# A change to a kernel

A Trainium2 kernel in Tile for eight cores. Each change is traced through the code before it is run; then its result is given, and at the end why.

## The inputs

From the reference program:

~~~python
kernel_name = 'mk_seq_preln_d2_jaxref_r8_c6674a'
~~~

The reference program's inputs, by name, type and shape, before any split over the cores:

~~~text
L0_attn_x: bfloat16 [32, 256, 128]
L0_attn_Wkqv: bfloat16 [16, 128, 264]
L0_attn_bkqv: bfloat16 [16, 264]
L0_attn_Wp: bfloat16 [128, 128]
L0_attn_bp: bfloat16 [128]
L0_ffn_gate_w: bfloat16 [16, 128]
L0_ffn_e_bias: bfloat16 [16]
L0_ffn_gate_proj: bfloat16 [16, 64, 128]
L0_ffn_up_proj: bfloat16 [16, 64, 128]
L0_ffn_down_proj: bfloat16 [16, 128, 64]
L0_ffn_shared_gate_w: bfloat16 [64, 128]
L0_ffn_shared_up_w: bfloat16 [64, 128]
L0_ffn_shared_down_w: bfloat16 [128, 64]
L1_attn_wq: bfloat16 [128, 128]
L1_attn_wk: bfloat16 [128, 128]
L1_attn_wv: bfloat16 [128, 128]
L1_attn_wo: bfloat16 [128, 128]
L1_ffn_w1: bfloat16 [128, 512]
L1_ffn_b1: bfloat16 [512]
L1_ffn_w2: bfloat16 [512, 128]
L1_ffn_b2: bfloat16 [128]
~~~

## The kernel

This version passes the check below. Parts that the changes do not touch are left out, as marked.

~~~python
import math
from concourse import mybir
import concourse.bass as bass
dt = mybir.dt
A = mybir.AluOpType
AF = mybir.ActivationFunctionType
AX = mybir.AxisListType
BF = dt.bfloat16
F32 = dt.float32
NB = 4
NT = 2
H = 16
def input_shard_spec():
    return {"L0_attn_x": (("core_a", "core_b", "hbm"), None, None)}
def kernel(tc, ins, outs):
    nc = tc.nc
    V, S, G, T = nc.vector, nc.scalar, nc.gpsimd, nc.tensor
    out = outs[0]
    from contextlib import ExitStack
    with ExitStack() as es:
        es.enter_context(nc.allow_low_precision(reason="bf16 operands"))
        wp = es.enter_context(tc.sbuf_pool(name="w", bufs=1))
        sb = es.enter_context(tc.sbuf_pool(name="sb", bufs=2))
        ps = es.enter_context(tc.psum_pool(name="ps", bufs=1))
        def big(name="big"):
            return ps.tile([128, 1024], F32, name=name, tag="big", bufs=2)
        def qs(name="qs", dtype=F32):
            return ps.tile([128, 512 if dtype == F32 else 1024], dtype, name=name, tag="qs", bufs=2)
        def sm(name="sm", dtype=F32):
            return ps.tile([128, 512 if dtype == F32 else 1024], dtype, name=name, tag="sm", bufs=1)
        def acc(name="acc"):
            return ps.tile([128, 512], F32, name=name, tag="acc", bufs=1)
        nc.scalar.preload_act_table_set("exp_and_others")
        x0 = wp.tile([128, NB, NT, 128], BF, name="x0")
        xin = ins["L0_attn_x"].rearrange("b (p t) d -> p b t d", t=NT)
        wkqv = sb.tile([128, H, 264], BF, name="wkqv", tag="hp", bufs=2)
# ... lines 37 to 39 left out
        bq = wp.tile([16, 264], BF, name="bq")
# ... lines 41 to 45 left out
        bvr = wp.tile([1, 144], BF, name="bvr")
# ... lines 47 to 49 left out
        wpj = wp.tile([128, 128], BF, name="wpj")
        nc.sync.dma_start(out=wpj[:], in_=ins["L0_attn_Wp"][:, :])
        bpr = wp.tile([1, 128], BF, name="bpr")
        nc.sync.dma_start(out=bpr[:], in_=ins["L0_attn_bp"][:].unsqueeze(0))
        gwn = wp.tile([16, 128], BF, name="gwn")
        nc.sync.dma_start(out=gwn[:], in_=ins["L0_ffn_gate_w"][:, :])
        b1r = wp.tile([1, 512], BF, name="b1r")
        nc.sync.dma_start(out=b1r[:], in_=ins["L1_ffn_b1"][:].unsqueeze(0))
        ebr = wp.tile([128, 16], BF, name="ebr")
        nc.sync.dma_start(out=ebr[:], in_=ins["L0_ffn_e_bias"][:].unsqueeze(0).to_broadcast([128, 16]))
        gpn = sb.tile([128, 8, 128], BF, name="gpn", tag="zc", bufs=5)
        nc.sync.dma_start(out=gpn[:], in_=ins["L0_ffn_gate_proj"].rearrange("(a e) i h -> (e i) a h", e=2))
        upn = sb.tile([128, 8, 128], BF, name="upn", tag="zc", bufs=5)
        nc.sync.dma_start(out=upn[:], in_=ins["L0_ffn_up_proj"].rearrange("(a e) i h -> (e i) a h", e=2))
        dpn = sb.tile([128, 16, 64], BF, name="dpn", tag="zc", bufs=5)
        nc.sync.dma_start(out=dpn[:], in_=ins["L0_ffn_down_proj"].rearrange("e h i -> h e i"))
        sgu = wp.tile([128, 128], BF, name="sgu")
        nc.sync.dma_start(out=sgu[0:64], in_=ins["L0_ffn_shared_gate_w"][:, :])
        nc.sync.dma_start(out=sgu[64:128], in_=ins["L0_ffn_shared_up_w"][:, :])
        sdn = wp.tile([128, 64], BF, name="sdn")
        nc.sync.dma_start(out=sdn[:], in_=ins["L0_ffn_shared_down_w"][:, :])
        wl1 = wp.tile([128, 4, 128], BF, name="wl1")
        for i, n in enumerate(("wq", "wk", "wv", "wo")):
            nc.sync.dma_start(out=wl1[:, i], in_=ins["L1_attn_" + n][:, :])
        w1 = wp.tile([128, 512], BF, name="w1")
        nc.sync.dma_start(out=w1[:], in_=ins["L1_ffn_w1"][:, :])
        w2 = wp.tile([128, 4, 128], BF, name="w2")
        nc.sync.dma_start(out=w2[:], in_=ins["L1_ffn_w2"].rearrange("(c p) d -> p c d", p=128))
        b2r = wp.tile([1, 128], BF, name="b2r")
        nc.sync.dma_start(out=b2r[:], in_=ins["L1_ffn_b2"][:].unsqueeze(0))
        ident = wp.tile([128, 128], BF, name="ident")
# ... lines 81 to 83 left out
        ones = wp.tile([1, 256], BF, name="ones")
        G.memset(ones[:], 1.0)
        mhalf = wp.tile([128, 2], F32, name="mhalf")
        G.memset(mhalf[:], -0.5)
        epsb = wp.tile([128, 1], F32, name="epsb")
        V.memset(epsb[:], 1e-5)
        warm = wp.tile([128, 512], BF, name="warm")
# ... lines 91 to 96 left out
        def act_last(i):
            lastact[0] = i
        def after(f, kind):
            if kind not in fence:
                fence[kind] = lastact[0]
            if fence[kind] is None:
                return f()
            with tc.issue_after(fence[kind].ins):
                return f()
        def ln_stats(xt, b0, nb):
            st = sb.tile([128, nb, NT, 6], F32, name="st", bufs=4)
            mv = sb.tile([128, nb, NT, 2], F32, name="mv", bufs=4)
            for b in range(nb):
                for t in range(NT):
                    V.bn_stats(st[:, b, t], xt[:, b0 + b, t])
            for b in range(nb):
                for t in range(NT):
                    V.bn_aggr(mv[:, b, t], st[:, b, t])
            return mv
        def rstd_act(rs, var):
            after(lambda: S.activation(rs, var, AF.Sqrt, bias=epsb[:]), "sqrt")
            V.reciprocal(rs, rs)
        def rstd_pool(mv):
            rs = sb.tile([128, NT], F32, name="rs", bufs=4)
            V.tensor_scalar(rs[:], mv[:, 0, :, 1], 1e-5, None, A.add)
            G.tensor_tensor(rs[:], rs[:], mhalf[:], A.pow)
            return rs
        def ln_apply(xt, b, mv, rs, xT, neng, ceng, pt, natural=False):
            xh = sb.tile([128, NT, 128], BF, name="xh", bufs=3)
            if neng in ("act", "mix"):
                nb_ = sb.tile([128, NT], F32, name="nb_", bufs=3)
                V.scalar_tensor_tensor(nb_[:], mv[:, :, 0], -1.0, rs, A.mult, A.mult)
            for t in range(NT):
                if neng == "act" or (neng == "mix" and t):
                    S.activation(xh[:, t], xt[:, b, t], AF.Identity, bias=nb_[:, t:t + 1], scale=rs[:, t:t + 1])
                else:
                    (V if neng == "mix" else neng).tensor_scalar(xh[:, t], xt[:, b, t], mv[:, t, 0:1], rs[:, t:t + 1], A.subtract, A.mult)
            for t in range(NT):
                T.transpose(pt[:, 128 * t:128 * t + 128], xh[:, t], ident[:])
            dst, src = xT[:, 256 * b:256 * b + 256], pt[:, 0:256]
            if natural:
                dst, src = dst.rearrange("p (i t) -> p t i", t=NT), src.rearrange("p (t i) -> p t i", t=NT)
            (S.copy if ceng == "act" else V.tensor_copy)(dst, src)
        def layernorm_T(xt, b, xT, neng=None, ceng="dve"):
            mv = ln_stats(xt, b, 1)
            if ceng == "act":
                rs = sb.tile([128, NT], F32, name="rs", bufs=4)
                rstd_act(rs[:], mv[:, 0, :, 1])
            else:
                rs = rstd_pool(mv)
            ln_apply(xt, b, mv[:, 0], rs[:], xT, neng or V, ceng, sm("pt", BF))
        x1T = wp.tile([128, 1024], BF, name="x1T")
        for b0 in (0, 2):
            mv = ln_stats(x0, b0, 2)
            rs = sb.tile([128, 2, NT], F32, name="rs0")
            V.tensor_scalar(rs[:], mv[:, :, :, 1], 1e-5, None, A.add)
            powi = G.tensor_tensor(rs[:], rs[:], mhalf[:].unsqueeze(2).to_broadcast([128, 2, NT]), A.pow)
            for b in (b0, b0 + 1):
                ln_apply(x0, b, mv[:, b - b0], rs[:, b - b0], x1T, V, "act", qs("pt0", BF), natural=True)
        mh = wp.tile([128, H, 128], BF, name="mh")
        qb = wp.tile([128, H], F32, name="qb")
        bqT = wp.tile([128, H], BF, name="bqT")
# ... lines 159 to 161 left out
        def prep_m(g):
            pw = big("pw")
            pwb = pw[:].bitcast(BF)
            for j in range(4):
# ... lines 166 to 168 left out
            wT = sb.tile([128, 4, 2, 128], BF, name="wT", tag="sq", bufs=2)
            wTg = wT[:].rearrange("p a s d -> p (a s d)")
            V.tensor_copy(wTg, pwb[:, 0:1024])
            pm = big("pm")
            for j in range(4):
                h = 4 * g + j
# ... lines 175 to 180 left out
        wv0 = wp.tile([128, 144], BF, name="wv0")
        def prep_v():
            V.tensor_copy(wv0[:, 0:128].rearrange("p (h e) -> p h e", e=8), wkqv[:, :, 256:264])
            V.tensor_copy(wv0[:, 128:144], qb[:])
        ebl = wp.tile([128, NB, NT, H], F32, name="ebl")
        rsum = wp.tile([128, NB * NT], F32, name="rsum")
        va = wp.tile([128, NB, NT, H, 9], BF, name="va")
        lrec = wp.tile([128, NB, NT, H], F32, name="lrec")
        x1 = wp.tile([128, NB, NT, 128], F32, name="x1")
        x2T = wp.tile([128, 1024], BF, name="x2T")
        scale = 1.0 / math.sqrt(128.0)
        def l0_v(b, safe=False):
            pv = qs("pv")
            p3 = pv[:, 0:288].rearrange("p (t c) -> p t c", t=NT)
            for t in range(NT):
                tok = slice(256 * b + 128 * t, 256 * b + 128 * t + 128)
                T.matmul(p3[:, t], lhsT=x1T[:, tok], rhs=wv0[:], start=True, stop=False)
                T.matmul(p3[:, t], lhsT=ones[:, 0:128], rhs=bvr[:], start=False, stop=True)
            pvv = p3[:, :, 0:128].rearrange("p t (h e) -> p t h e", e=8)
            if safe:
                V.tensor_copy(va[:, b, :, :, 0:8], pvv)
                G.memset(va[:, b, :, :, 8:9], 1.0)
            else:
                S.activation(ebl[:, b], p3[:, :, 128:144], AF.Exp, scale=scale)
                V.tensor_tensor(va[:, b, :, :, 0:8], pvv, ebl[:, b].unsqueeze(3).to_broadcast([128, NT, H, 8]), A.mult)
                G.tensor_copy(va[:, b, :, :, 8:9], ebl[:, b].unsqueeze(3))
        qTs = {}
        def l0_q(b, g, safe=False):
            if g == 0:
                qTs[b] = sb.tile([128, H, 256], BF, name="qT", tag="qT", bufs=2)
            qT = qTs[b]
            for k in range(2):
                h0 = 4 * g + 2 * k
                pq = qs("pq")
                for j in range(2):
                    T.matmul(pq[:, 256 * j:256 * j + 256], lhsT=mh[:, h0 + j], rhs=x1T[:, 256 * b:256 * b + 256])
                if safe:
                    V.tensor_tensor(qT[:, h0:h0 + 2], pq[:].rearrange("p (j n) -> p j n", j=2),
                                    qb[:, h0:h0 + 2].unsqueeze(2).to_broadcast([128, 2, 256]), A.add)
                else:
                    (S.copy if g % 2 == 1 and k == 1 else V.tensor_copy)(qT[:, h0:h0 + 2].rearrange("p j n -> p (j n)"), pq[:])
        def l0_attention(b, hook=None):
            qT = qTs[b]
            p0 = sb.tile([128, H, 256], BF, name="p0", tag="hp", bufs=2)
            p1 = sb.tile([128, H, 128], BF, name="p1", tag="zc", bufs=5)
            po = acc("po")
            exp = lambda f: f()
            def av(hs):
                for h in hs:
                    T.matmul(po[:, 9 * h:9 * h + 9], lhsT=p0[:, h, 0:128], rhs=va[:, b, 0, h], start=(h == 0), stop=False)
                    o = 144 + 9 * h
                    T.matmul(po[:, o:o + 9], lhsT=p0[:, h, 128:256], rhs=va[:, b, 0, h], start=False, stop=False)
                    T.matmul(po[:, o:o + 9], lhsT=p1[:, h], rhs=va[:, b, 1, h], start=False, stop=(h == H - 1))
            for g in range(4):
                pS = big("pS")
                for k in range(2):
                    h0 = 4 * g + 2 * k
                    T.matmul(pS[:, 512 * k:512 * k + 512], lhsT=x1T[:, 256 * b:256 * b + 128], rhs=qT[:, h0:h0 + 2, :])
                act_last(exp(lambda: S.activation(p0[:, 4 * g:4 * g + 4].rearrange("p a n -> p (a n)"), pS[:], AF.Exp, scale=scale)))
                G.affine_select(p0[:, 4 * g:4 * g + 4, 0:128], p0[:, 4 * g:4 * g + 4, 0:128],
                                pattern=[[0, 4], [1, 128]], compare_op=A.is_ge, fill=0.0, base=0, channel_multiplier=-1)
                if g % 2 == 1:
                    h0 = 4 * (g - 1)
                    pS = big("pS1")
                    for k in range(2):
                        T.matmul(pS[:, 512 * k:512 * k + 512], lhsT=x1T[:, 256 * b + 128:256 * b + 256],
                                 rhs=qT[:, h0 + 4 * k:h0 + 4 * k + 4, 128:256])
                    act_last(exp(lambda: S.activation(p1[:, h0:h0 + 8].rearrange("p a n -> p (a n)"), pS[:], AF.Exp, scale=scale)))
                    G.affine_select(p1[:, h0:h0 + 8], p1[:, h0:h0 + 8],
                                    pattern=[[0, 8], [1, 128]], compare_op=A.is_ge, fill=0.0, base=0, channel_multiplier=-1)
                if hook is not None:
                    hook(g)
                if b + 1 < NB:
                    if g == 2:
                        l0_v(b + 1)
                    l0_q(b + 1, g)
                if g == 2:
                    av(range(0, 8))
            av(range(8, 16))
            l0_finish(b, po)
        def l0_finish(b, po):
            po4 = po[:, 0:288].rearrange("p (a e) -> p a e", e=9)
            lr = lrec[:, b].rearrange("p t h -> p (t h)")
            V.reciprocal(lr, po4[:, :, 8])
            sa = sb.tile([128, NT, 128], BF, name="sa")
            V.tensor_tensor(sa[:].rearrange("p t (h e) -> p (t h) e", e=8), po4[:, :, 0:8],
                            lr.unsqueeze(2).to_broadcast([128, 32, 8]), A.mult)
            proj_residual(sa, b, wpj, bpr, x0, x1, natural=True)
            layernorm_T(x1, b, x2T, V)
        def proj_residual(sa, b, w, brow, xi, xo, natural=False):
            pt = sm("ptp", BF)
            for t in range(NT):
                T.transpose(pt[:, 128 * t:128 * t + 128], sa[:, t], ident[:])
            saT = sb.tile([128, 256], BF, name="saT")
            V.tensor_copy(saT[:], pt[:, 0:256])
            pp = sm("pp")
            for t in range(NT):
                o = pp[:, 128 * t:128 * t + 128]
                T.matmul(o, lhsT=saT[:, t:256:2] if natural else saT[:, 128 * t:128 * t + 128], rhs=w, start=True, stop=brow is None)
                if brow is not None:
                    T.matmul(o, lhsT=ones[:, 0:128], rhs=brow[:], start=False, stop=True)
            V.tensor_tensor(xo[:, b].rearrange("p t d -> p (t d)"), xi[:, b].rearrange("p t d -> p (t d)"), pp[:, 0:256], A.add)
        tri4 = wp.tile([128, 4, 4], dt.uint32, name="tri4")
        V.memset(tri4[:], 0)
        for g in range(1, 4):
            V.memset(tri4[:, g, 0:g], 1)
        eb5 = wp.tile([128, 16], F32, name="eb5")
        V.tensor_scalar(eb5[:], ebr[:], 0.5, None, A.add)
        zfill = wp.tile([128, 16], F32, name="zfill")
        for e in range(16):
            V.memset(zfill[:, e:e + 1], -1e-30 * (e + 1))
        selp = wp.tile([128, 8, 2, 64], BF, name="selp")
# ... lines 293 to 296 left out
        bdm = wp.tile([128, 4, 9], F32, name="bdm")
# ... lines 298 to 300 left out
        wTt = wp.tile([128, 1024], BF, name="wTt")
        with tc.issue_after(powi.ins):
            G.memset(wTt[:], 0.0)
        gwT = wp.tile([128, 16], BF, name="gwT")
        def router(c, safe=False):
            NT = 4
# ... lines 307 to 309 left out
            sc = sb.tile([128, NT, 16], F32, name="sc")
            f = lambda a: a[:].rearrange("p t e -> p (t e)")
            ch = sb.tile([128, NT, 16], F32, name="ch")
            if safe:
                S.activation(f(sc), pl[:, 0:64], AF.Exp, scale=-1.0)
                V.tensor_scalar(f(sc), f(sc), 1.0, None, A.add)
                V.reciprocal(f(sc), f(sc))
                V.tensor_tensor(ch[:], sc[:], ebr[:].unsqueeze(1).to_broadcast([128, NT, 16]), A.add)
            else:
                S.activation(f(sc), pl[:, 0:64], AF.Tanh, scale=0.5)
                V.scalar_tensor_tensor(ch[:], sc[:], 0.5, eb5[:].unsqueeze(1).to_broadcast([128, NT, 16]), A.mult, A.add)
            c4 = ch[:].rearrange("p t (g j k) -> p (t g) j k", j=2, k=2)
            hi = sb.tile([128, 16, 2], F32, name="hi")
            pr2 = sb.tile([128, 16, 2], F32, name="lo")
            V.tensor_tensor(hi[:], c4[:, :, :, 0], c4[:, :, :, 1], A.max)
            V.tensor_tensor(pr2[:], c4[:, :, :, 0], c4[:, :, :, 1], A.add)
            t1 = sb.tile([128, 2, 16], F32, name="t1")
            V.tensor_tensor(t1[:, 0], hi[:, :, 0], hi[:, :, 1], A.add)
            V.tensor_tensor(t1[:, 1], pr2[:, :, 0], pr2[:, :, 1], A.max)
            gs = sb.tile([128, NT, 4], F32, name="gs")
            V.tensor_tensor(gs[:].rearrange("p t g -> p (t g)"), t1[:, 0], t1[:, 1], A.max)
            if not safe:
                V.tensor_scalar(f(sc), f(sc), 0.5, 0.5, A.mult, A.add)
            cm = sb.tile([128, NT, 4, 4], F32, name="cm")
            ce = sb.tile([128, NT, 4, 4], F32, name="ce")
# ... lines 335 to 341 left out
            rk = sb.tile([128, NT, 4], F32, name="rk")
            V.tensor_reduce(rk[:].rearrange("p t g -> p (t g)"), cm[:].rearrange("p t g k -> p (t g) k"), AX.X, A.add)
            tp = sb.tile([128, NT, 16], F32, name="tp")
            V.tensor_copy(tp[:], zfill[:].unsqueeze(1).to_broadcast([128, NT, 16]))
            gmf = sb.tile([128, NT, 16], dt.uint32, name="gmf")
            V.tensor_scalar(gmf[:].rearrange("p t (g k) -> p (t g) k", k=4),
                            rk[:].rearrange("p t g -> p (t g)").unsqueeze(2).to_broadcast([128, 16, 4]), 2.0, None, A.is_lt)
            V.copy_predicated(f(tp), f(gmf), f(ch))
            m8 = sb.tile([128, NT, 8], F32, name="m8")
# ... lines 351 to 353 left out
            q8 = sb.tile([128, NT, 16], F32, name="q8")
            for t in range(NT):
                V.match_replace(out=q8[:, t], in_to_replace=m8[:, t], in_values=tp[:, t], imm_value=1e30)
            wr = sb.tile([128, NT, 16], F32, name="wr")
            V.scalar_tensor_tensor(f(wr), f(q8), 1e29, f(sc), A.is_ge, A.mult)
            V.tensor_reduce(rsum[:, 4 * c:4 * c + 4], wr[:], AX.X, A.add)
            sm_ = sb.tile([128, NT], F32, name="sm_")
            V.tensor_scalar(sm_[:], rsum[:, 4 * c:4 * c + 4], 1e-20, 1.0 / 2.5, A.add, A.mult)
            V.reciprocal(sm_[:], sm_[:])
            wb = sb.tile([128, NT, 16], BF, name="wb")
# ... lines 364 to 369 left out
        guT = wp.tile([128, 2, 8, 128], BF, name="guT")
        sguT = wp.tile([128, 128], BF, name="sguT")
        dT = wp.tile([128, 8, 128], BF, name="dT")
        sdT = wp.tile([64, 128], BF, name="sdT")
        wl1T = wp.tile([128, 4, 128], BF, name="wl1T")
        def prep_router():
            pt = sm("ptg", BF)
            T.transpose(pt[:, 0:16], gwn[:], ident[0:16, 0:16])
            V.tensor_copy(gwT[:], pt[:, 0:16])
        def prep_moe():
            for s, src in ((0, gpn), (1, upn)):
                pt = qs("ptm", BF)
                for a in range(8):
                    T.transpose(pt[:, 128 * a:128 * a + 128], src[:, a], ident[:])
                V.tensor_copy(guT[:, s].rearrange("p a d -> p (a d)"), pt[:])
            pt = qs("ptm", BF)
            for a in range(8):
                T.transpose(pt[:, 128 * a:128 * a + 128], dpn[:, 2 * a:2 * a + 2].rearrange("p e i -> p (e i)"), ident[:])
            V.tensor_copy(dT[:].rearrange("p a d -> p (a d)"), pt[:])
            pt = qs("ptm", BF)
            T.transpose(pt[:, 0:128], sgu[:], ident[:])
            T.transpose(pt[0:64, 128:256], sdn[:], ident[:])
            for i in range(4):
                T.transpose(pt[:, 256 + 128 * i:384 + 128 * i], wl1[:, i], ident[:])
            V.tensor_copy(sguT[:], pt[:, 0:128])
            V.tensor_copy(sdT[:], pt[0:64, 128:256])
            V.tensor_copy(wl1T[:].rearrange("p a d -> p (a d)"), pt[:, 256:768])
        x2 = wp.tile([128, NB, NT, 128], F32, name="x2")
        x3T = wp.tile([128, 1024], BF, name="x3T")
        hTs = {}
        def moe_up(c):
            tok = slice(512 * c, 512 * c + 512)
            hT = hTs[c] = sb.tile([128, 9, 512], BF, name="hT", tag="hp", bufs=2)
            for a in (8, 0, 1, 2, 3, 4, 5, 6, 7):
                pg = big("pg")
                n = 128 if a < 8 else 64
                if a < 8:
                    T.matmul(pg[:, 0:512], lhsT=guT[:, 0, a], rhs=x2T[:, tok])
                    T.matmul(pg[:, 512:1024], lhsT=guT[:, 1, a], rhs=x2T[:, tok])
                else:
                    T.matmul(pg[0:64, 0:512], lhsT=sguT[:, 0:64], rhs=x2T[:, tok])
                    T.matmul(pg[0:64, 512:1024], lhsT=sguT[:, 64:128], rhs=x2T[:, tok])
                sg = sb.tile([128, 512], BF, name="sg", bufs=4)
                act_last(after(lambda: S.activation(sg[0:n], pg[0:n, 0:512], AF.Silu), f"silu{c}"))
                V.tensor_tensor(hT[0:n, a], sg[0:n], pg[0:n, 512:1024], A.mult)
                yield
        def moe_down(c, offload):
            hT = hTs[c]
            tok = slice(512 * c, 512 * c + 512)
            for a in range(8):
                pw = qs("pwb")
                T.matmul(pw[:], lhsT=selp[:, a].rearrange("p j i -> p (j i)"), rhs=wTt[:, tok])
                if offload:
                    wb = sb.tile([128, 512], BF, name="wbs", tag="h1", bufs=4)
                    S.copy(wb[:], pw[:])
                    (G if a % 2 == 0 and a < 6 else V).tensor_tensor(hT[:, a], hT[:, a], wb[:], A.mult)
                else:
                    V.tensor_tensor(hT[:, a], hT[:, a], pw[:], A.mult)
                yield
            py = sm("py")
            for t in range(4):
                o = py[:, 128 * t:128 * t + 128]
                tt = slice(128 * t, 128 * t + 128)
                T.matmul(o, lhsT=hT[0:64, 8, tt], rhs=sdT[:], start=True, stop=False)
                for a in range(8):
                    T.matmul(o, lhsT=hT[:, a, tt], rhs=dT[:, a], start=False, stop=(a == 7))
                if t == 1:
                    yield
            b = 2 * c
            V.tensor_tensor(x2[:, b:b + 2].rearrange("p b t d -> p (b t d)"), x1[:, b:b + 2].rearrange("p b t d -> p (b t d)"), py[:], A.add)
            yield
            mv = ln_stats(x2, b, 2)
            rs = sb.tile([128, 2, NT], F32, name="rs2")
            if c == 0:
                V.tensor_scalar(rs[:], mv[:, :, :, 1], 1e-5, None, A.add)
                G.tensor_tensor(rs[:], rs[:], mhalf[:].unsqueeze(2).to_broadcast([128, 2, NT]), A.pow)
            else:
                rstd_act(rs[:], mv[:, :, :, 1])
            yield
            pt = sm("pt3", BF)
            for bb in range(2):
                xh = sb.tile([128, NT, 128], BF, name="xh", bufs=3)
                nb_ = sb.tile([128, NT], F32, name="nb_", bufs=3)
                V.scalar_tensor_tensor(nb_[:], mv[:, bb, :, 0], -1.0, rs[:, bb], A.mult, A.mult)
                for t in range(NT):
                    if t == 0:
                        V.tensor_scalar(xh[:, t], x2[:, b + bb, t], mv[:, bb, t, 0:1], rs[:, bb, t:t + 1], A.subtract, A.mult)
                    else:
                        S.activation(xh[:, t], x2[:, b + bb, t], AF.Identity, bias=nb_[:, t:t + 1], scale=rs[:, bb, t:t + 1])
                for t in range(NT):
                    o = 256 * bb + 128 * t
                    T.transpose(pt[:, o:o + 128], xh[:, t], ident[:])
            V.tensor_copy(x3T[:, tok], pt[:, 0:512])
            yield
        call = wp.tile([128, NB, NT, 32], F32, name="call")
        fq = [wp.tile([128, NT, 16, 32], BF, name=f"fq{i}") for i in range(2)]
        fk = [wp.tile([128, NT, 16, 32], BF, name=f"fk{i}") for i in range(2)]
# ... lines 467 to 475 left out
        v9 = wp.tile([128, NB, NT, H, 9], BF, name="v9")
        nv9 = wp.tile([128, NB, NT, H, 9], BF, name="nv9")
        with tc.issue_after(powi.ins):
            G.memset(v9[:, :, :, :, 8:9], 1.0)
        with tc.issue_after(powi.ins):
            G.memset(nv9[:, :, :, :, 8:9], -1.0)
        lrec1 = wp.tile([128, NB, NT, H], F32, name="lrec1")
        fqT = wp.tile([128, NB, 4, 256], BF, name="fqT")
        fkT = wp.tile([128, NB, 4, 256], BF, name="fkT")
        gbd = wp.tile([128, NB, 4, 36], BF, name="gbd")
        x3 = wp.tile([128, NB, NT, 128], F32, name="x3")
        x4T = wp.tile([128, 1024], BF, name="x4T")
        def l1_features_gen(b):
            Fq, Fk = fq[b % 2], fk[b % 2]
            pqkv = big("pqkv")
            p3 = pqkv[:].rearrange("p (t c) -> p t c", t=NT)
            for t in range(NT):
                T.matmul(p3[:, t, 0:384], lhsT=x3T[:, 256 * b + 128 * t:256 * b + 128 * t + 128],
                         rhs=wl1T[:, 0:3].rearrange("p a d -> p (a d)"))
            qkv = sb.tile([128, NT, 384], F32, name="qkv", bufs=2)
            S.copy(qkv[:], p3[:, :, 0:384])
            vv = qkv[:, :, 256:384].rearrange("p t (h e) -> p t h e", e=8)
            G.tensor_copy(v9[:, b, :, :, 0:8], vv)
            G.tensor_scalar(nv9[:, b, :, :, 0:8], vv, -1.0, 0.0, A.mult, A.add)
            sq = sb.tile([128, NT, 32, 8], F32, name="sq", tag="sq", bufs=2)
            G.tensor_tensor(sq[:].rearrange("p t h e -> p t (h e)"), qkv[:, :, 0:256], qkv[:, :, 0:256], A.mult)
            yield
            n2 = sb.tile([128, NT, 32], F32, name="n2")
            V.tensor_reduce(n2[:].rearrange("p t h -> p (t h)"), sq[:].rearrange("p t h e -> p (t h) e"), AX.X, A.add)
            c = call[:, b]
            V.tensor_scalar(c, n2[:], -1.0, 1.0, A.mult, A.add)
            al = sb.tile([128, NT, 32], F32, name="al")
            V.reciprocal(al[:], c)
            yield
            qh = sb.tile([128, NT, 32, 8], BF, name="qh")
            V.tensor_tensor(qh[:], qkv[:, :, 0:256].rearrange("p t (h e) -> p t h e", e=8),
                            al[:].unsqueeze(3).to_broadcast([128, NT, 32, 8]), A.mult)
            G.tensor_copy(Fq[:, :, :, 0:8], qh[:, :, 0:16])
            G.tensor_scalar(Fk[:, :, :, 0:8], qh[:, :, 16:32], -4.0, 0.0, A.mult, A.add)
            sq2 = sb.tile([128, NT, 32, 8], F32, name="sq2", tag="sq", bufs=2)
            S.activation(sq2[:].rearrange("p t h e -> p (t h e)"), qh[:].rearrange("p t h e -> p (t h e)"), AF.Square)
            V.tensor_reduce(n2[:].rearrange("p t h -> p (t h)"), sq2[:].rearrange("p t h e -> p (t h) e"), AX.X, A.add)
            yield
            aa = sb.tile([128, NT, 32, 2], F32, name="aa")
            V.tensor_tensor(aa[:, :, 0:16, 0], n2[:, :, 0:16], c[:, :, 0:16], A.mult)
            V.tensor_copy(aa[:, :, 0:16, 1], al[:, :, 0:16])
            V.scalar_tensor_tensor(aa[:, :, 16:32, 1], n2[:, :, 16:32], 2.0, c[:, :, 16:32], A.mult, A.mult)
            V.tensor_scalar(aa[:, :, 16:32, 0], al[:, :, 16:32], 2.0, None, A.mult)
            hb = sb.tile([128, NT, 32, 2], BF, name="hb")
            lb = sb.tile([128, NT, 32, 2], BF, name="lb")
# ... lines 526 to 531 left out
            G.tensor_copy(Fk[:, :, :, 10:14:3], lb[:, :, 16:32])
            for F, FT in ((Fq, fqT), (Fk, fkT)):
                yield
                pt = qs("ptf", BF)
                for g in range(4):
                    for t in range(NT):
                        T.transpose(pt[:, 256 * g + 128 * t:256 * g + 128 * t + 128],
                                    F[:, t, 4 * g:4 * g + 4].rearrange("p h r -> p (h r)"), ident[:])
                (V.tensor_copy if F is Fq else S.copy)(FT[:, b].rearrange("p g n -> p (g n)"), pt[:])
            yield
            pg = qs("pgb")
            for g in range(4):
                for t in range(NT):
                    T.matmul(pg[:, 36 * g:36 * g + 36], lhsT=Fk[:, t, 4 * g:4 * g + 4].rearrange("p h r -> p (h r)"),
                             rhs=v9[:, b, t, 4 * g:4 * g + 4].rearrange("p h e -> p (h e)"), start=(t == 0), stop=(t == 1))
            V.tensor_tensor(gbd[:, b], pg[:, 0:144].rearrange("p (g c) -> p g c", g=4),
                            bdm[:].rearrange("p j e -> p (j e)").unsqueeze(1).to_broadcast([128, 4, 36]), A.mult)
        unit = [0]
        def l1_attention(b, filler):
            po = acc("po1")
            for g in range(4):
                for t in range(NT):
                    T.matmul(po[:, 144 * t + 36 * g:144 * t + 36 * g + 36], lhsT=fqT[:, b, g, 128 * t:128 * t + 128],
                             rhs=gbd[:, b, g], start=(g == 0 and t == 0), stop=False)
            def av(hp, tT):
                for k in range(2):
                    h = 2 * hp + k
                    for t in range(NT):
                        for m in range(NT):
                            T.matmul(po[:, 144 * t + 9 * h:144 * t + 9 * h + 9], lhsT=tT[:, k, m, 128 * t:128 * t + 128],
                                     rhs=nv9[:, b, m, h], start=False, stop=(h == H - 1 and t == 1 and m == 1))
            pend = []
            for hp in range(8):
                pz = big("pz")
                for k in range(2):
                    h = 2 * hp + k
                    g, j = h // 4, h % 4
                    for m in range(NT):
                        T.matmul(pz[:, 512 * k + 256 * m:512 * k + 256 * m + 256],
                                 lhsT=fkT[32 * j:32 * j + 32, b, g, 128 * m:128 * m + 128],
                                 rhs=fqT[32 * j:32 * j + 32, b, g, :])
                tT = sb.tile([128, 2, NT, 256], BF, name="tT", bufs=5)
                tt = tT[:].rearrange("p h m n -> p (h m n)")
                u = unit[0]
                unit[0] += 1
                kind = (2, 0, 2, 0, 2, 0, 2, 1)[u % 8]
                if kind == 0:
                    z2 = sb.tile([128, 1024], F32, name="z2", tag="zc", bufs=5)
                    S.activation(z2[:], pz[:], AF.Square)
                    after(lambda: S.activation(tt, z2[:], AF.Sqrt, bias=neg1[:]), "sqrt")
                elif kind == 1:
                    u_ = sb.tile([128, 1024], BF, name="u_", bufs=2)
                    V.tensor_scalar(u_[:], pz[:], -1.0, 0.0, A.add, A.max)
                    y_ = sb.tile([128, 1024], BF, name="y_", bufs=1)
                    V.tensor_scalar(y_[:], u_[:], 2.0, None, A.add)
                    z2 = sb.tile([128, 1024], BF, name="z2", tag="zc", bufs=5)
                    V.tensor_tensor(z2[:], y_[:], u_[:], A.mult)
                    after(lambda: S.activation(tt, z2[:], AF.Sqrt, bias=tiny[:]), "sqrt")
                else:
                    z2 = sb.tile([128, 1024], F32, name="zc", tag="zc", bufs=5)
                    V.tensor_scalar(z2[:], pz[:], 1.0, None, A.max)
                    G.tensor_tensor(z2[:], z2[:], z2[:], A.mult)
                    after(lambda: S.activation(tt, z2[:], AF.Sqrt, bias=neg1[:]), "sqrt")
                pend.append((hp, tT))
                if len(pend) > 3:
                    av(*pend.pop(0))
                filler()
            for p in pend:
                av(*p)
            return l1_norm(b, po)
        def l1_norm(b, po):
            po4 = po[:, 0:288].rearrange("p (a e) -> p a e", e=9)
            lr = lrec1[:, b].rearrange("p t h -> p (t h)")
            V.reciprocal(lr, po4[:, :, 8])
            sa = sb.tile([128, NT, 128], BF, name="sa")
            V.tensor_tensor(sa[:].rearrange("p t (h e) -> p (t h) e", e=8), po4[:, :, 0:8],
                            lr.unsqueeze(2).to_broadcast([128, 32, 8]), A.mult)
            return sa
        def l1_post_gen(b, sa, dst):
            proj_residual(sa, b, wl1T[:, 3], None, x2, x3)
            yield
            layernorm_T(x3, b, x4T, "mix", "act")
            yield
            yield from ffn_gen(b, dst)
        neg1 = wp.tile([128, 1], F32, name="neg1")
        V.memset(neg1[:], -1.0 + 1e-6)
        tiny = wp.tile([128, 1], F32, name="tiny")
        V.memset(tiny[:], 1e-6)
        YW = NT * 128 + 1
        yo = wp.tile([128, NB, YW], BF, name="yo")
        with tc.issue_after(powi.ins):
            G.memset(yo[:, :, YW - 1:YW], 0.0)
        every = wp.tile([128, NB, 8, YW], BF, name="every")
        def ffn_gen(b, dst):
            tb = slice(256 * b, 256 * b + 256)
            rT = sb.tile([128, 4, 256], BF, name="rT")
            ph2 = [qs("ph"), qs("ph")]
            for c in range(4):
                o = ph2[c // 2][:, 256 * (c % 2):256 * (c % 2) + 256]
                T.matmul(o, lhsT=w1[:, 128 * c:128 * c + 128], rhs=x4T[:, tb], start=True, stop=False)
                T.matmul(o, lhsT=b1r[:, 128 * c:128 * c + 128], rhs=ones[:], start=False, stop=True)
            for c in range(2):
                r2 = rT[:, 2 * c:2 * c + 2].rearrange("p a n -> p (a n)")
                if c:
                    S.activation(r2, ph2[c][:], AF.Relu)
                else:
                    V.tensor_scalar(r2, ph2[c][:], 0.0, None, A.max)
            yield
            py = qs("py2")
            for t in range(NT):
                o = py[:, 128 * t:128 * t + 128]
                for c in range(4):
                    T.matmul(o, lhsT=rT[:, c, 128 * t:128 * t + 128], rhs=w2[:, c], start=(c == 0), stop=False)
                T.matmul(o, lhsT=ones[:, 0:128], rhs=b2r[:], start=False, stop=True)
            V.tensor_tensor(dst[:, b, 0:256], x3[:, b].rearrange("p t d -> p (t d)"), py[:, 0:256], A.add)
        onesq = wp.tile([128, 128], BF, name="onesq")
        with tc.issue_after(powi.ins):
            G.memset(onesq[:], 1.0)
        bad = wp.tile([128, 1], dt.int32, name="bad")
        def guard():
            okm = sb.tile([128, 1032], BF, name="okm", tag="sq", bufs=2)
            o = 0
            for src, n, tests in ((lrec[:].rearrange("p b t h -> p (b t h)"), 128, ((1e-20, A.is_ge), (1e20, A.is_le))),
                                  (ebl[:].rearrange("p b t h -> p (b t h)"), 128, ((1e-8, A.is_ge), (1e8, A.is_le))),
                                  (call[:].rearrange("p b t h -> p (b t h)"), 256, ((-1.0, A.is_le), (-1e6, A.is_ge))),
                                  (rsum[:], 8, ((1e-3, A.is_ge),))):
                for v, op in tests:
                    V.tensor_scalar(okm[:, o:o + n], src, v, 1.0, op, A.mult)
                    o += n
            pk = qs("pk")
            for i in range(3):
                T.matmul(pk[:, 0:344], lhsT=onesq[:], rhs=okm[:, 344 * i:344 * i + 344], start=(i == 0), stop=(i == 2))
            cnt = sb.tile([128, 1], F32, name="cnt")
            V.tensor_reduce(cnt[:], pk[:, 0:344], AX.X, A.add)
            V.tensor_scalar(yo[:, 2, YW - 1:YW], cnt[:], 128.0 * 1032.0 - 0.5, None, A.is_lt)
        def l0_safe(b):
            l0_v(b, True)
            for g in range(4):
                l0_q(b, g, True)
            qT = qTs[b]
            po = acc("po")
            for t in range(NT):
                for h in range(H):
                    pS = qs("pSs")
                    T.matmul(pS[:, 0:256], lhsT=qT[:, h, 128 * t:128 * t + 128], rhs=x1T[:, 256 * b:256 * b + 256])
                    s_ = sb.tile([128, 256], F32, name="s_", tag="sq", bufs=2)
# ... lines 678 to 680 left out
                    nm = sb.tile([128, 1], F32, name="nm")
                    V.tensor_reduce(nm[:], s_[:], AX.X, A.max)
                    V.tensor_scalar(nm[:], nm[:], -scale, None, A.mult)
                    pr = sb.tile([128, 256], BF, name="pr", tag="saT")
                    S.activation(pr[:], s_[:], AF.Exp, scale=scale, bias=nm[:])
                    av_rows(po, t, h, pr, va[:, b])
            l0_finish(b, po)
        def av_rows(po, t, h, pr, v):
            pt = sm("pts", BF)
            for m in range(NT):
                T.transpose(pt[:, 128 * m:128 * m + 128], pr[:, 128 * m:128 * m + 128], ident[:])
            pT = sb.tile([128, 256], BF, name="pT", tag="sa")
            V.tensor_copy(pT[:], pt[:, 0:256])
            o = 144 * t + 9 * h
            for m in range(NT):
                T.matmul(po[:, o:o + 9], lhsT=pT[:, 128 * m:128 * m + 128], rhs=v[:, m, h],
                         start=(t == 0 and h == 0 and m == 0), stop=(t == 1 and h == H - 1 and m == 1))
        def l1_safe(b, identf, selc):
# ... lines 699 to 704 left out
            n2 = sb.tile([128, NT, 32], F32, name="n2")
            c = sb.tile([128, NT, 32], F32, name="al")
            FT = []
            for k in range(2):
                F = sb.tile([128, NT, 16, 32], F32, name="Fs", tag="zc", bufs=5)
                V.memset(F[:].rearrange("p t h r -> p (t h r)"), 0.0)
                qk = p3[:, :, 128 * k:128 * k + 128].rearrange("p t (h e) -> p t h e", e=8)
                sq = sb.tile([128, NT, 16, 8], F32, name="sqs", tag="sq", bufs=2)
# ... lines 713 to 715 left out
                for t in range(NT):
                    V.tensor_reduce(n2[:, t, 16 * k:16 * k + 16], sq[:, t], AX.X, A.add)
                V.tensor_scalar(c[:, :, 16 * k:16 * k + 16], n_, -1.0, 1.0, A.mult, A.add)
                V.memset(F[:, :, :, 8 + (1 - k):9 + (1 - k)], 1.0)
                V.tensor_copy(F[:, :, :, 8 + k:9 + k], n_.unsqueeze(3))
                if k == 1:
                    V.tensor_scalar(F[:, :, :, 0:8], F[:, :, :, 0:8], -2.0, None, A.mult)
                    V.tensor_copy(F[:, :, :, 10:11], c[:, :, 16:32].unsqueeze(3))
                fT = sb.tile([128, 4, 256], F32, name="fTs", tag="zc", bufs=5)
                for g in range(4):
# ... lines 726 to 728 left out
                    S.copy(fT[:, g], pt[:, 0:256])
                FT.append(fT)
            fqs, fks = FT
            po = acc("po1")
            for t in range(NT):
                for h in range(H):
                    g, j = h // 4, h % 4
                    r = slice(32 * j, 32 * j + 32)
                    pz = qs("pzs")
                    T.matmul(pz[:, 0:256], lhsT=fqs[r, g, 128 * t:128 * t + 128], rhs=fks[r, g])
                    T.matmul(pz[:, 256:512], lhsT=selc[r], rhs=fks[r, g])
                    ds = sb.tile([128, 256], F32, name="ds", tag="sg", bufs=4)
                    V.tensor_scalar(ds[:], pz[:, 256:512], c[:, t, h:h + 1], 1e-6, A.mult, A.max)
                    V.reciprocal(ds[:], ds[:])
                    rs = sb.tile([128, 256], F32, name="rss", tag="h1", bufs=4)
                    V.tensor_tensor(ds[:], ds[:], pz[:, 0:256], A.mult)
                    V.tensor_scalar(ds[:], ds[:], 0.0, None, A.max)
                    S.activation(rs[:], ds[:], AF.Sqrt)
                    V.tensor_scalar(ds[:], ds[:], 1.0, None, A.add)
                    S.activation(ds[:], ds[:], AF.Sqrt)
                    V.tensor_tensor(rs[:], rs[:], ds[:], A.add)
                    nm = sb.tile([128, 1], F32, name="nm")
                    V.tensor_reduce(nm[:], rs[:], AX.X, A.min)
                    V.reciprocal(rs[:], rs[:])
                    V.tensor_scalar(rs[:], rs[:], nm[:], None, A.mult)
                    pr = sb.tile([128, 256], BF, name="pr", tag="saT")
                    V.tensor_tensor(pr[:], rs[:], rs[:], A.mult)
                    av_rows(po, t, h, pr, v9[:, b])
            return l1_norm(b, po)
        def fallback():
            identf = sb.tile([128, 128], F32, name="identf", tag="qh")
            V.tensor_copy(identf[:], ident[:])
            selc = sb.tile([128, 128], F32, name="selc", tag="qh")
            G.memset(selc[:], 0.0)
            for j in range(4):
                G.affine_select(selc[:], selc[:], pattern=[[0, 128]], compare_op=A.not_equal, fill=1.0,
                                base=-(32 * j + 10), channel_multiplier=1)
            for b in range(NB):
                l0_safe(b)
            for c in range(2):
                drain([router(c, True)])
                drain([moe_up(c)])
                drain([moe_down(c, False)])
            for b in range(NB):
                sa = l1_safe(b, identf[:], selc)
                drain([l1_post_gen(b, sa, yo)])
        fgen = {b: l1_features_gen(b) for b in range(NB)}
        def step(gens, n=1):
            def run():
                k = n
                while gens and k:
                    try:
                        next(gens[0])
                        k -= 1
                    except StopIteration:
                        gens.pop(0)
            return run
        def drain(gens):
            for g in gens:
                for _ in g:
                    pass
        def hook0(g):
            if g < 2:
                prep_m(g + 2)
                l0_q(0, g + 2)
            if g == 1:
                prep_v()
                l0_v(0)
                prep_router()
# ... lines 798 to 800 left out
        r = [router(0), router(1)]
        def weave(main, gens):
            fill = step(gens)
            for _ in main:
                fill()
            drain(gens)
        def hook3(g):
            if g == 2:
                drain([r[0]])
        for b in range(NB):
            l0_attention(b, {0: hook0, 3: hook3}.get(b))
            if b == 0:
                prep_moe()
            if b == 1:
                next(r[0])
        drain([moe_up(0)])
        next(r[1])
        drain([moe_down(0, True)])
        weave(moe_up(1), [fgen[0]])
        od = out.rearrange("(r b) (p t) d -> p b r (t d)", b=NB, t=NT)
        def send(cc, b):
            cc.remote_dma_broadcast_einops(every[:, b], yo[:, b], remote_sem=cc.sems[b], repeat="R p f -> S p R f")
        def receive(cc, b):
            cc.wait_inc(cc.sems[b], 16, acquire=[every[:, b]])
            nc.sync.dma_start(out=od[:, b], in_=every[:, b, :, 0:256])
        with tc.collective(replica_groups=[list(range(8))], shared_outs=[every[:]], sems=NB) as cc:
            post = []
            for b in range(NB):
                gens = post + [[r[1], moe_down(1, False), fgen[1]], [fgen[2]], [fgen[3]], []][b]
                sa = l1_attention(b, step(gens, 3 if b == 0 else 2))
                drain(gens)
                post = [l1_post_gen(b, sa, yo)]
                if b == 2:
                    guard()
                if b > 0:
                    send(cc, b - 1)
            drain(post)
            send(cc, NB - 1)
            for b in range(3):
                receive(cc, b)
            V.tensor_reduce(bad[:], every[:, 2, :, YW - 1], AX.X, A.max)
            flag = nc.values_load(bad[0:1, 0:1], min_val=0, max_val=1)
            receive(cc, 3)
        with tc.If(flag > 0):
            fence.update(silu0=None, silu1=None, sqrt=None, exp3=None)
            fallback()
            with tc.collective(replica_groups=[list(range(8))], shared_outs=[every[:]], sems=NB) as cc:
                for b in range(NB):
                    send(cc, b)
                for b in range(NB):
                    receive(cc, b)
~~~

## The check

Each version is built for the chip and then run in the instruction-level simulator with its race detector on. The run must end, and the outputs must be finite and agree with the reference within bounds. A version can fail by a data race, a semaphore race, a deadlock, NaN or inf, wrong values, a read of memory that it has not written, or a refusal by the build. The simulator fills memory that was never written with NaN and refuses most reads of bytes that still belong to an earlier tile. Tile gives a tile its slot at its first write; tiles of one tag take their slots in the order in which the code first writes them, while other ready work may be reordered; a deadlock over slots is found when the kernel is built.

## Change 1, to the kernel above

~~~diff
--- before.py
+++ after.py
@@ -219,6 +219,7 @@
                                     qb[:, h0:h0 + 2].unsqueeze(2).to_broadcast([128, 2, 256]), A.add)
                 else:
                     (S.copy if g % 2 == 1 and k == 1 else V.tensor_copy)(qT[:, h0:h0 + 2].rearrange("p j n -> p (j n)"), pq[:])
+        tails = []
         def l0_attention(b, hook=None):
             qT = qTs[b]
             p0 = sb.tile([128, H, 256], BF, name="p0", tag="hp", bufs=2)
@@ -250,14 +251,20 @@
                                     pattern=[[0, 8], [1, 128]], compare_op=A.is_ge, fill=0.0, base=0, channel_multiplier=-1)
                 if hook is not None:
                     hook(g)
+                if g == 1:
+                    for f in tails:
+                        f()
+                    tails.clear()
                 if b + 1 < NB:
                     if g == 2:
                         l0_v(b + 1)
                     l0_q(b + 1, g)
                 if g == 2:
                     av(range(0, 8))
-            av(range(8, 16))
-            l0_finish(b, po)
+            def tail():
+                av(range(8, 16))
+                l0_finish(b, po)
+            tails.append(tail)
         def l0_finish(b, po):
             po4 = po[:, 0:288].rearrange("p (a e) -> p a e", e=9)
             lr = lrec[:, b].rearrange("p t h -> p (t h)")
@@ -547,58 +554,53 @@
             V.tensor_tensor(gbd[:, b], pg[:, 0:144].rearrange("p (g c) -> p g c", g=4),
                             bdm[:].rearrange("p j e -> p (j e)").unsqueeze(1).to_broadcast([128, 4, 36]), A.mult)
         unit = [0]
-        def l1_attention(b, filler):
-            po = acc("po1")
-            for g in range(4):
+        def l1_unit(b, hp):
+            pz = big("pz")
+            for k in range(2):
+                h = 2 * hp + k
+                g, j = h // 4, h % 4
+                for m in range(NT):
+                    T.matmul(pz[:, 512 * k + 256 * m:512 * k + 256 * m + 256],
+                             lhsT=fkT[32 * j:32 * j + 32, b, g, 128 * m:128 * m + 128],
+                             rhs=fqT[32 * j:32 * j + 32, b, g, :])
+            tT = sb.tile([128, 2, NT, 256], BF, name="tT", bufs=5)
+            tt = tT[:].rearrange("p h m n -> p (h m n)")
+            u = unit[0]
+            unit[0] += 1
+            kind = (2, 0, 2, 0, 2, 0, 2, 1)[u % 8]
+            if kind == 0:
+                z2 = sb.tile([128, 1024], F32, name="z2", tag="zc", bufs=5)
+                S.activation(z2[:], pz[:], AF.Square)
+                after(lambda: S.activation(tt, z2[:], AF.Sqrt, bias=neg1[:]), "sqrt")
+            elif kind == 1:
+                u_ = sb.tile([128, 1024], BF, name="u_", bufs=2)
+                V.tensor_scalar(u_[:], pz[:], -1.0, 0.0, A.add, A.max)
+                y_ = sb.tile([128, 1024], BF, name="y_", bufs=1)
+                V.tensor_scalar(y_[:], u_[:], 2.0, None, A.add)
+                z2 = sb.tile([128, 1024], BF, name="z2", tag="zc", bufs=5)
+                V.tensor_tensor(z2[:], y_[:], u_[:], A.mult)
+                after(lambda: S.activation(tt, z2[:], AF.Sqrt, bias=tiny[:]), "sqrt")
+            else:
+                z2 = sb.tile([128, 1024], F32, name="zc", tag="zc", bufs=5)
+                V.tensor_scalar(z2[:], pz[:], 1.0, None, A.max)
+                G.tensor_tensor(z2[:], z2[:], z2[:], A.mult)
+                after(lambda: S.activation(tt, z2[:], AF.Sqrt, bias=neg1[:]), "sqrt")
+            return tT
+        po1 = {}
+        def l1_av(b, hp, tT):
+            if hp == 0:
+                po1[b] = acc("po1")
+                for g in range(4):
+                    for t in range(NT):
+                        T.matmul(po1[b][:, 144 * t + 36 * g:144 * t + 36 * g + 36], lhsT=fqT[:, b, g, 128 * t:128 * t + 128],
+                                 rhs=gbd[:, b, g], start=(g == 0 and t == 0), stop=False)
+            for k in range(2):
+                h = 2 * hp + k
                 for t in range(NT):
-                    T.matmul(po[:, 144 * t + 36 * g:144 * t + 36 * g + 36], lhsT=fqT[:, b, g, 128 * t:128 * t + 128],
-                             rhs=gbd[:, b, g], start=(g == 0 and t == 0), stop=False)
-            def av(hp, tT):
-                for k in range(2):
-                    h = 2 * hp + k
-                    for t in range(NT):
-                        for m in range(NT):
-                            T.matmul(po[:, 144 * t + 9 * h:144 * t + 9 * h + 9], lhsT=tT[:, k, m, 128 * t:128 * t + 128],
-                                     rhs=nv9[:, b, m, h], start=False, stop=(h == H - 1 and t == 1 and m == 1))
-            pend = []
-            for hp in range(8):
-                pz = big("pz")
-                for k in range(2):
-                    h = 2 * hp + k
-                    g, j = h // 4, h % 4
                     for m in range(NT):
-                        T.matmul(pz[:, 512 * k + 256 * m:512 * k + 256 * m + 256],
-                                 lhsT=fkT[32 * j:32 * j + 32, b, g, 128 * m:128 * m + 128],
-                                 rhs=fqT[32 * j:32 * j + 32, b, g, :])
-                tT = sb.tile([128, 2, NT, 256], BF, name="tT", bufs=5)
-                tt = tT[:].rearrange("p h m n -> p (h m n)")
-                u = unit[0]
-                unit[0] += 1
-                kind = (2, 0, 2, 0, 2, 0, 2, 1)[u % 8]
-                if kind == 0:
-                    z2 = sb.tile([128, 1024], F32, name="z2", tag="zc", bufs=5)
-                    S.activation(z2[:], pz[:], AF.Square)
-                    after(lambda: S.activation(tt, z2[:], AF.Sqrt, bias=neg1[:]), "sqrt")
-                elif kind == 1:
-                    u_ = sb.tile([128, 1024], BF, name="u_", bufs=2)
-                    V.tensor_scalar(u_[:], pz[:], -1.0, 0.0, A.add, A.max)
-                    y_ = sb.tile([128, 1024], BF, name="y_", bufs=1)
-                    V.tensor_scalar(y_[:], u_[:], 2.0, None, A.add)
-                    z2 = sb.tile([128, 1024], BF, name="z2", tag="zc", bufs=5)
-                    V.tensor_tensor(z2[:], y_[:], u_[:], A.mult)
-                    after(lambda: S.activation(tt, z2[:], AF.Sqrt, bias=tiny[:]), "sqrt")
-                else:
-                    z2 = sb.tile([128, 1024], F32, name="zc", tag="zc", bufs=5)
-                    V.tensor_scalar(z2[:], pz[:], 1.0, None, A.max)
-                    G.tensor_tensor(z2[:], z2[:], z2[:], A.mult)
-                    after(lambda: S.activation(tt, z2[:], AF.Sqrt, bias=neg1[:]), "sqrt")
-                pend.append((hp, tT))
-                if len(pend) > 3:
-                    av(*pend.pop(0))
-                filler()
-            for p in pend:
-                av(*p)
-            return l1_norm(b, po)
+                        T.matmul(po1[b][:, 144 * t + 9 * h:144 * t + 9 * h + 9], lhsT=tT[:, k, m, 128 * t:128 * t + 128],
+                                 rhs=nv9[:, b, m, h], start=False, stop=(h == H - 1 and t == 1 and m == 1))
+            return l1_norm(b, po1[b]) if hp == 7 else None
         def l1_norm(b, po):
             po4 = po[:, 0:288].rearrange("p (a e) -> p a e", e=9)
             lr = lrec1[:, b].rearrange("p t h -> p (t h)")
@@ -804,15 +806,19 @@
             for _ in main:
                 fill()
             drain(gens)
+        def hook2(g):
+            if g == 2:
+                next(r[0])
         def hook3(g):
             if g == 2:
                 drain([r[0]])
         for b in range(NB):
-            l0_attention(b, {0: hook0, 3: hook3}.get(b))
+            l0_attention(b, {0: hook0, 2: hook2, 3: hook3}.get(b))
             if b == 0:
                 prep_moe()
-            if b == 1:
-                next(r[0])
+        for f in tails:
+            f()
+        tails.clear()
         drain([moe_up(0)])
         next(r[1])
         drain([moe_down(0, True)])
@@ -824,18 +830,31 @@
             cc.wait_inc(cc.sems[b], 16, acquire=[every[:, b]])
             nc.sync.dma_start(out=od[:, b], in_=every[:, b, :, 0:256])
         with tc.collective(replica_groups=[list(range(8))], shared_outs=[every[:]], sems=NB) as cc:
-            post = []
-            for b in range(NB):
-                gens = post + [[r[1], moe_down(1, False), fgen[1]], [fgen[2]], [fgen[3]], []][b]
-                sa = l1_attention(b, step(gens, 3 if b == 0 else 2))
-                drain(gens)
-                post = [l1_post_gen(b, sa, yo)]
+            def finish(b, sa):
+                yield from l1_post_gen(b, sa, yo)
                 if b == 2:
                     guard()
-                if b > 0:
-                    send(cc, b - 1)
-            drain(post)
-            send(cc, NB - 1)
+                send(cc, b)
+            queue = [r[1], moe_down(1, False), fgen[1], fgen[2], fgen[3]]
+            pend = []
+            def retire():
+                b, hp, tT = pend.pop(0)
+                sa = l1_av(b, hp, tT)
+                if sa is not None:
+                    queue.insert(0, finish(b, sa))
+            for b in range(NB):
+                if fgen[b] in queue:
+                    k = queue.index(fgen[b])
+                    drain(queue[:k + 1])
+                    del queue[:k + 1]
+                for hp in range(8):
+                    pend.append((b, hp, l1_unit(b, hp)))
+                    if len(pend) > 3:
+                        retire()
+                    step(queue, 3 if b == 0 else 2)()
+            while pend:
+                retire()
+            drain(queue)
             for b in range(3):
                 receive(cc, b)
             V.tensor_reduce(bad[:], every[:, 2, :, YW - 1], AX.X, A.max)
~~~

### Trace

1. The diff, hunk by hunk.
 - `tails = []`: a Python list, no memory.
 - `l0_attention`: `av(range(8, 16))` and `l0_finish(b, po)` become a closure that runs in the next call after `hook(1)`. This stretches `p0` (tag "hp", 2 slots), `p1` ("zc", 5) and `po` ("acc", 1 bank), and moves `x1`, `x2T`, `lrec` and "sm" uses.
 - `l1_attention` splits into `l1_unit` ("big", "zc", `tT` with 5 slots) and `l1_av` ("acc").
 - `next(r[0])` moves from after batch 1 to `hook2` at g == 2. The last tail runs before `moe_up(0)`.
 - The collective block has one `queue`, one `pend` over all batches, and a `finish` generator holding post, `guard` and `send`.

2. Closure binding. Does a deferred `tail` see the wrong `b` or `po`? Each call of `l0_attention` has its own `b`, `po`, `p0`, `p1` and `av`, so tail(0) keeps batch 0. The list is cleared after its run and appended at the end of the call: tail(0) runs in b=1, tail(1) in b=2, tail(2) in b=3, tail(3) in the printed loop after. Each runs once.

3. The single "acc" bank. `po = acc("po")` for b=1 is called before tail(0) has run. Does po(1) wait for a reader that comes after it? The slot goes at the first write, which is `av(range(0, 8))` at g == 2. Tail(0) is written at g == 1, and its last reads of po(0), the reciprocal and the multiply in `l0_finish`, come there. Release precedes the next first write in code order. For b=3, po(3) follows tail(2) in the same way. Within po, `start=(h == 0)` is still the only clearing matmul; the Trainium skill's PSUM page says it clears the whole bank's bits, and heads 8 to 15 with start=False come later with no other group opened in that bank between.

4. The "hp" slots, in first-write order: wkqv, p0(0), p0(1), p0(2), p0(3), hT(0), hT(1). p0(1) takes wkqv's slot, whose printed last reader is `prep_v` at b=0, g=1. p0(2), first written at b=2 g=0, needs p0(0), read last in tail(0) at b=1. p0(3) needs p0(1), finished by tail(1) at b=2 g=1. hT(0) needs p0(2), finished at b=3 g=1. hT(1) needs p0(3), finished by the loop over `tails` before `moe_up(0)`. No cycle arises.

5. The "zc" slots: gpn, upn, dpn, p1(0), p1(1), p1(2), p1(3). p1(1) has the fifth slot while p1(0) is still live. p1(2) takes gpn's, released by `prep_moe`, which is written after attention 0. Later z2 tiles take dpn's slot and then p1 slots whose tails are all written. Closed.

6. Does any consumer of `x2T` come before its now later writer? `hook2` calls `next(r[0])` at b=2, g=2; router(0) serves batches 0 and 1, and tail(1) ran at b=2, g=1. Lines 307 to 309 are left out, so which tokens are read is taken from `4 * c` in `rsum`. `moe_up(0)` reads tokens 0 to 511, `next(r[1])` needs batches 2 and 3; all tails have run. `gwT` is written in b=0.

7. "sm" has one slot. Does the router, suspended from b=2 g=2 to b=3 g=2, meet tail(2) on it? Tail(2) at b=3 g=1 writes `ptp`, `pp`, `pt`. The earlier order also had l0_finish(2) between the two router pieces, and the relative order of router piece and l0_finish(1), l0_finish(2) is unchanged: finish 1, piece, finish 2, rest. The router's own PSUM lines are unseen, but this sequence is the same one.

8. Fences. `silu0` takes `lastact[0]`, the last exp of b=3; the tail uses `rstd_pool` (ceng "dve"), so it adds no Sqrt. `sqrt` is first fixed at `l1_unit` unit 1 or rstd_act, after all Silus outside `fallback` have been traced. The anchor is always an earlier instruction.

9. L1 `pend` by hand. b=0: hp 0, 1, 2 appended; at hp3 length 4, (0,0) retires. After hp7 there remain (0,5), (0,6), (0,7). b=1: hp0 retires (0,5), hp1 (0,6), hp2 (0,7), which inserts finish(0); hp3 retires (1,0). `tT` therefore has at most 4 live of 5. `po1[1]` is first written at (1,0), after `l1_norm` for batch 0 was traced at (0,7), so the single "acc" bank passes cleanly.

10. Are the features ready when a unit reads them? For b=1, if `fgen[1]` is still in `queue`, everything through it is drained; if absent, it was exhausted and popped. During b=0 there are 24 steps: the rest of r[1], 12 yields of `moe_down(1)`, at least 6 of fgen[1], and perhaps some of fgen[2]. An early fgen[2] reads `x3T` for batch 2, written by moe_down(1) ahead of it in the queue. It writes `fq[0]`, whose last readers are in fgen[0], already drained in `weave`. fgen[3] follows fgen[1] likewise on `fq[1]`.

11. Inserting finish(0) at the front may suspend another generator. Which PSUM tile could be half used? `moe_down` yields with `py` ("sm") open at t == 1, and finish writes "sm". But moe_down(1) lies before fgen[1], so it is exhausted at the start of b=1, before finish(0) exists. A suspended fgen yields before `pt = qs("ptf")` and before `pg`, and `pqkv` is copied out ahead of its first yield, so the printed yields hold no open bank. Lines 526 to 531 are left out.

12. SBUF for a suspended fgen: it can hold `qkv`, `al`, `n2` and "sq" tiles. finish uses `saT`, `xh`, `nb_`, `rs`, `st`, `mv`, `rT`. Only `guard` takes "sq", in finish(2), inserted at b=3 hp2; at b=3's start fgen[3] was drained. The same fact means that `call` for all four batches is written before guard reads it, and `rsum` and `lrec` earlier still.

13. Sends. finish(b) does the write of `yo[:, b, 0:256]`, then guard for b == 2 writes column 256, then `send(cc, b)`. finish(0) takes three yields plus the end, so with 2 steps per unit it ends at b=1 hp3, before finish(1) arrives at b=2 hp2. finish(2) ends in b=3 and finish(3) in `drain(queue)`: order 0, 1, 2, 3, one send per semaphore, each before its `receive`. All cores trace the same order.

14. Leftovers: `fallback` calls `l1_safe`, `l1_norm`, `l1_post_gen` and `l0_finish`, all still defined; `l1_attention` has no remaining printed caller. No new tile enlarges SBUF or PSUM, and no operand changes engine.

15. Weighing: no fault has followed from the printed lines. The riskiest access is po(b+1) on the one "acc" bank while tail(b) is pending; it is closed by running `tails` at `g == 1`, ahead of `av(range(0, 8))` at `g == 2`. The remaining doubt lies in the unseen router and feature lines. The forecast is a pass.

Verdict before the run: it passes the check (chance of passing: 88 in 100).

### Result

The version passed the check.

## Why change 1 passed

A near version read memory that it had not written, or went out of bounds:

~~~text
concourse.bass_interp.WorkerFailure: Worker process crashed during simulation: 1 (exit code 1), 2 (exit code 1), 3 (exit code 1), 4 (exit code 1), 5 (exit code 1), 6 (exit code 1), 7 (exit code 1), 8 (exit code 1)
Worker 1 raised RuntimeError: Attempt to read data for sbuf tensor x2T_237 (id: 49) accessed memory that's uninitialized
(The other workers' errors are in this exception's `raised`, and on stderr.)
~~~

From that version to this one:

~~~diff
--- before.py
+++ after.py
@@ -807,13 +807,14 @@
                 fill()
             drain(gens)
+        def hook2(g):
+            if g == 2:
+                next(r[0])
         def hook3(g):
             if g == 2:
                 drain([r[0]])
         for b in range(NB):
-            l0_attention(b, {0: hook0, 3: hook3}.get(b))
+            l0_attention(b, {0: hook0, 2: hook2, 3: hook3}.get(b))
             if b == 0:
                 prep_moe()
-            if b == 1:
-                next(r[0])
         for f in tails:
             f()
~~~

The weakest place is the first piece of `router(0)`. It is taken to read `x2T` tokens 0 to 511 (lines 307 to 309 are left out, so likely), and batch 1's half, 256 to 511, is written by `layernorm_T(x1, b, x2T, V)` in `l0_finish(1)`. The change moves that call into `tail`, which is only appended in attention 1 and runs in attention 2 under `if g == 1`, after `hook(g)`.

The near version kept `if b == 1: next(r[0])` after attention 1. There tail(0) had run, but tail(1) had not. Its run stopped with `x2T_237` "accessed memory that's uninitialized", which fits batch 1's half. The rule comes from the code and the message: a read traced before its only writer has no earlier write to wait for, so nothing holds it back.

The passing version drops that call and adds `hook2`, which does `next(r[0])` at g == 2 of b == 2, one round after the tails. In the kernel before the change, `l0_finish(b, po)` stood inside attention 1, so the old place was safe. `r[1]` is safe too: the loop over `tails` precedes `moe_up(0)` and `next(r[1])`.

On a chip. No chip run of this version is shown, and a pass in the simulator leaves that open.

The trace in hindsight. The forecast was right. Step 6 decided it, placing tail(1) at b=2, g=1 ahead of `hook2` at g=2; step 15 instead named the single "acc" bank as riskiest, closed by the same `tails` line.

Step 8 is false in "first fixed at `l1_unit` unit 1 or rstd_act": unit 0 has kind 2, whose branch already calls `after(..., "sqrt")`, so the fence is fixed there. Outside `fallback`, the Silus are still all traced earlier, in `moe_up(0)` and the `weave` of `moe_up(1)`.

Steps 6 and 7 rested on the unseen router lines, step 11 on lines 526 to 531. For the paths that ran, the pass settles the slot order, the `x2T` order and the sends; whether the `fallback` arm executed is not printed.

To carry over. When a block's tail is deferred into a later iteration, find each consumer of what the tail writes, generators advanced by `next` included, and check that it is traced after the tail's new place.
